# Shorter tail for the last batch: the final state product, group-norm apply, gating and output moved to VectorE, the output projection split into two PSUM banks and two stores, and convolution steps re-spaced

A Trainium2 kernel in raw Bass, reviewed for correctness before it was run.

## The reference

~~~python
import numpy as np
import jax
import jax.numpy as jnp
def _softmax(x, axis=-1):
    return jax.nn.softmax(x, axis=axis)
def _gelu(x):
    return jax.nn.gelu(x, approximate=True)
def _silu(x):
    return jax.nn.silu(x)
def _sigmoid(x):
    return jax.nn.sigmoid(x)
def _layernorm(x, axis=-1, eps=1e-05):
    m = jnp.mean(x, axis=axis, keepdims=True)
    v = jnp.var(x, axis=axis, keepdims=True)
    return (x - m) / jnp.sqrt(v + eps)
def _scatter_add(tgt, idx, src, axis=0):
    return tgt.at[idx].add(src)
def _segment_sum(src, seg, n):
    return jax.ops.segment_sum(src, seg, n)
kernel_name = 'mk_recurrent_d1_jaxref_r8_f67bcb'
def setup_inputs(seed: int=0):
    np.random.seed(seed)
    _w = jnp.asarray
    def _L0_attn_setup():
        import jax, jax.numpy as jnp
        import numpy as np
        DM, DS, KW, GROUPS = (128, 16, 4, 8)
        BATCH, SEQ = (4, 256)
        EPS = 1e-05
        def _layer_norm(x, g, b):
            mu = jnp.mean(x, axis=-1, keepdims=True)
            var = jnp.var(x, axis=-1, keepdims=True)
            return (x - mu) * jax.lax.rsqrt(var + EPS) * g + b
        def _group_norm(y_bcl, g, b):
            B_, C_, L_ = y_bcl.shape
            yg = y_bcl.reshape(B_, GROUPS, C_ // GROUPS, L_)
            mu = jnp.mean(yg, axis=(2, 3), keepdims=True)
            var = jnp.var(yg, axis=(2, 3), keepdims=True)
            yg = (yg - mu) * jax.lax.rsqrt(var + EPS)
            return yg.reshape(B_, C_, L_) * g[None, :, None] + b[None, :, None]
        def _forward(u, in_proj_w, conv_w, conv_b, out_proj_w, ln_g, ln_b, gn_g, gn_b, A_log, D):
            B_, L_, _ = u.shape
            h = _layer_norm(u, ln_g, ln_b)
            proj = jnp.einsum('bld,od->blo', h, in_proj_w)
            x = proj[..., 0 * DM:1 * DM]
            z = proj[..., 1 * DM:2 * DM]
            dt_raw = proj[..., 2 * DM:3 * DM]
            res = proj[..., 3 * DM:4 * DM]
            Bm = proj[..., 4 * DM:4 * DM + DS]
            Cm = proj[..., 4 * DM + DS:4 * DM + 2 * DS]
            sg = proj[..., 4 * DM + 2 * DS:4 * DM + 3 * DS]
            xc = jax.lax.conv_general_dilated(x.transpose(0, 2, 1), conv_w, window_strides=(1,), padding=[(KW - 1, 0)], feature_group_count=DM, dimension_numbers=('NCH', 'OIH', 'NCH'))
            xc = jax.nn.silu(xc + conv_b[None, :, None]).transpose(0, 2, 1)
            dt = jax.nn.softplus(dt_raw)
            A = -jnp.exp(A_log)
            def step(hstate, t_in):
                dt_t, B_t, C_t, sg_t, x_t = t_in
                dA = jnp.exp(dt_t[..., None] * A)
                hstate = dA * hstate + dt_t[..., None] * B_t[:, None, :] * x_t[..., None]
                y_t = jnp.sum(hstate * C_t[:, None, :], axis=-1)
                s_t = jnp.mean(hstate * jax.nn.sigmoid(sg_t)[:, None, :], axis=1)
                return (hstate, (y_t, s_t))
            tm = lambda a: jnp.swapaxes(a, 0, 1)
            h0 = jnp.zeros((B_, DM, DS), dtype=u.dtype)
            _, (ys, ss) = jax.lax.scan(step, h0, (tm(dt), tm(Bm), tm(Cm), tm(sg), tm(xc)))
            y = tm(ys) + xc * D
            s_seq = tm(ss)
            y = _group_norm(y.transpose(0, 2, 1), gn_g, gn_b).transpose(0, 2, 1)
            y = y * jax.nn.silu(z)
            out = jnp.einsum('blf,of->blo', jnp.concatenate([y, s_seq], axis=-1), out_proj_w)
            return out + res + u
        key = jax.random.key(seed)
        ks = jax.random.split(key, 8)
        proj_dim = 3 * DS + 4 * DM
        A_log = jnp.log(jnp.broadcast_to(jnp.arange(1, DS + 1, dtype=jnp.float32), (DM, DS)))
        return {'u': jax.random.normal(ks[0], (BATCH, SEQ, DM), dtype=jnp.float32), 'in_proj_w': jax.random.normal(ks[1], (proj_dim, DM), dtype=jnp.float32) / np.sqrt(DM), 'conv_w': jax.random.normal(ks[2], (DM, 1, KW), dtype=jnp.float32) / np.sqrt(KW), 'conv_b': jnp.zeros((DM,), dtype=jnp.float32), 'out_proj_w': jax.random.normal(ks[3], (DM, DS + DM), dtype=jnp.float32) / np.sqrt(DS + DM), 'ln_g': jnp.ones((DM,), dtype=jnp.float32), 'ln_b': jnp.zeros((DM,), dtype=jnp.float32), 'gn_g': jnp.ones((DM,), dtype=jnp.float32), 'gn_b': jnp.zeros((DM,), dtype=jnp.float32), 'A_log': A_log, 'D': jnp.ones((DM,), dtype=jnp.float32)}
    _L0_attn_in = _L0_attn_setup()
    def _L0_ffn_setup():
        import jax, jax.numpy as jnp
        import numpy as np
        TOP_K = 2
        key = jax.random.key(seed)
        ks = jax.random.split(key, 8)
        B, S, D = (2, 256, 128)
        N_r, N_s = (16, 2)
        u = jax.random.normal(ks[0], (B, S, D), dtype=jnp.float32)
        centroids = jax.random.normal(ks[1], (N_r, D), dtype=jnp.float32)
        expert_biases = jnp.zeros((N_r,), dtype=jnp.float32)
        Wr = jax.random.normal(ks[2], (N_r, D, D), dtype=jnp.float32) * (1.0 / np.sqrt(D))
        br = jax.random.normal(ks[3], (N_r, D), dtype=jnp.float32) * 0.01
        Ws = jax.random.normal(ks[4], (N_s, D, D), dtype=jnp.float32) * (1.0 / np.sqrt(D))
        bs = jax.random.normal(ks[5], (N_s, D), dtype=jnp.float32) * 0.01
        return {'u': u, 'centroids': centroids, 'expert_biases': expert_biases, 'Wr': Wr, 'br': br, 'Ws': Ws, 'bs': bs}
    _L0_ffn_in = _L0_ffn_setup()
    _d = {'L0_attn_u': _L0_attn_in['u'], 'L0_attn_in_proj_w': _L0_attn_in['in_proj_w'], 'L0_attn_conv_w': _L0_attn_in['conv_w'], 'L0_attn_conv_b': _L0_attn_in['conv_b'], 'L0_attn_out_proj_w': _L0_attn_in['out_proj_w'], 'L0_attn_ln_g': _L0_attn_in['ln_g'], 'L0_attn_ln_b': _L0_attn_in['ln_b'], 'L0_attn_gn_g': _L0_attn_in['gn_g'], 'L0_attn_gn_b': _L0_attn_in['gn_b'], 'L0_attn_A_log': _L0_attn_in['A_log'], 'L0_attn_D': _L0_attn_in['D'], 'L0_ffn_centroids': _L0_ffn_in['centroids'], 'L0_ffn_expert_biases': _L0_ffn_in['expert_biases'], 'L0_ffn_Wr': _L0_ffn_in['Wr'], 'L0_ffn_br': _L0_ffn_in['br'], 'L0_ffn_Ws': _L0_ffn_in['Ws'], 'L0_ffn_bs': _L0_ffn_in['bs']}
    _x0 = _d['L0_attn_u']
    _d['L0_attn_u'] = jax.random.normal(jax.random.fold_in(jax.random.key(seed), 1), (4, 512, 128), dtype=_x0.dtype)
    del _x0
    return _d
def reference(L0_attn_u, L0_attn_in_proj_w, L0_attn_conv_w, L0_attn_conv_b, L0_attn_out_proj_w, L0_attn_ln_g, L0_attn_ln_b, L0_attn_gn_g, L0_attn_gn_b, L0_attn_A_log, L0_attn_D, L0_ffn_centroids, L0_ffn_expert_biases, L0_ffn_Wr, L0_ffn_br, L0_ffn_Ws, L0_ffn_bs):
    def _L0_attn_ref(u, in_proj_w, conv_w, conv_b, out_proj_w, ln_g, ln_b, gn_g, gn_b, A_log, D):
        import jax, jax.numpy as jnp
        import numpy as np
        DM, DS, KW, GROUPS = (128, 16, 4, 8)
        BATCH, SEQ = (4, 256)
        EPS = 1e-05
        def _layer_norm(x, g, b):
            mu = jnp.mean(x, axis=-1, keepdims=True)
            var = jnp.var(x, axis=-1, keepdims=True)
            return (x - mu) * jax.lax.rsqrt(var + EPS) * g + b
        def _group_norm(y_bcl, g, b):
            B_, C_, L_ = y_bcl.shape
            yg = y_bcl.reshape(B_, GROUPS, C_ // GROUPS, L_)
            mu = jnp.mean(yg, axis=(2, 3), keepdims=True)
            var = jnp.var(yg, axis=(2, 3), keepdims=True)
            yg = (yg - mu) * jax.lax.rsqrt(var + EPS)
            return yg.reshape(B_, C_, L_) * g[None, :, None] + b[None, :, None]
        def _forward(u, in_proj_w, conv_w, conv_b, out_proj_w, ln_g, ln_b, gn_g, gn_b, A_log, D):
            B_, L_, _ = u.shape
            h = _layer_norm(u, ln_g, ln_b)
            proj = jnp.einsum('bld,od->blo', h, in_proj_w)
            x = proj[..., 0 * DM:1 * DM]
            z = proj[..., 1 * DM:2 * DM]
            dt_raw = proj[..., 2 * DM:3 * DM]
            res = proj[..., 3 * DM:4 * DM]
            Bm = proj[..., 4 * DM:4 * DM + DS]
            Cm = proj[..., 4 * DM + DS:4 * DM + 2 * DS]
            sg = proj[..., 4 * DM + 2 * DS:4 * DM + 3 * DS]
            xc = jax.lax.conv_general_dilated(x.transpose(0, 2, 1), conv_w, window_strides=(1,), padding=[(KW - 1, 0)], feature_group_count=DM, dimension_numbers=('NCH', 'OIH', 'NCH'))
            xc = jax.nn.silu(xc + conv_b[None, :, None]).transpose(0, 2, 1)
            dt = jax.nn.softplus(dt_raw)
            A = -jnp.exp(A_log)
            def step(hstate, t_in):
                dt_t, B_t, C_t, sg_t, x_t = t_in
                dA = jnp.exp(dt_t[..., None] * A)
                hstate = dA * hstate + dt_t[..., None] * B_t[:, None, :] * x_t[..., None]
                y_t = jnp.sum(hstate * C_t[:, None, :], axis=-1)
                s_t = jnp.mean(hstate * jax.nn.sigmoid(sg_t)[:, None, :], axis=1)
                return (hstate, (y_t, s_t))
            tm = lambda a: jnp.swapaxes(a, 0, 1)
            h0 = jnp.zeros((B_, DM, DS), dtype=u.dtype)
            _, (ys, ss) = jax.lax.scan(step, h0, (tm(dt), tm(Bm), tm(Cm), tm(sg), tm(xc)))
            y = tm(ys) + xc * D
            s_seq = tm(ss)
            y = _group_norm(y.transpose(0, 2, 1), gn_g, gn_b).transpose(0, 2, 1)
            y = y * jax.nn.silu(z)
            out = jnp.einsum('blf,of->blo', jnp.concatenate([y, s_seq], axis=-1), out_proj_w)
            return out + res + u
        return _forward(u, in_proj_w, conv_w, conv_b, out_proj_w, ln_g, ln_b, gn_g, gn_b, A_log, D)
    def _L0_ffn_ref(u, centroids, expert_biases, Wr, br, Ws, bs):
        import jax, jax.numpy as jnp
        import numpy as np
        TOP_K = 2
        N_r = centroids.shape[0]
        N_s = Ws.shape[0]
        raw_scores = jnp.einsum('bsd,ed->bse', u, centroids)
        s = jax.nn.softmax(raw_scores + expert_biases, axis=-1)
        topk_vals, topk_idx = jax.lax.top_k(s, TOP_K)
        g_topk = jnp.sum(jax.nn.one_hot(topk_idx, N_r, dtype=s.dtype) * topk_vals[..., None], axis=-2)
        xe = jnp.einsum('bsd,eod->bseo', u, Wr) + br
        routed = jnp.einsum('bse,bseo->bso', g_topk, xe)
        shared = (jnp.einsum('bsd,eod->bso', u, Ws) + jnp.sum(bs, axis=0)) / N_s
        return u + routed + shared
    x = L0_attn_u
    xn = _layernorm(x, axis=-1)
    s = _L0_attn_ref(xn, L0_attn_in_proj_w, L0_attn_conv_w, L0_attn_conv_b, L0_attn_out_proj_w, L0_attn_ln_g, L0_attn_ln_b, L0_attn_gn_g, L0_attn_gn_b, L0_attn_A_log, L0_attn_D)
    g = _silu(_L0_ffn_ref(xn, L0_ffn_centroids, L0_ffn_expert_biases, L0_ffn_Wr, L0_ffn_br, L0_ffn_Ws, L0_ffn_bs))
    x = x + s * g
    return x
_drawn_inputs = setup_inputs
def setup_inputs(seed=0):
    import zlib
    import numpy as np
    out = dict(_drawn_inputs(seed))
    spreads = {'L0_attn_conv_b': (0.0, 0.316),
     'L0_attn_ln_g': (1.0, 0.2),
     'L0_attn_ln_b': (0.0, 0.1),
     'L0_attn_gn_g': (1.0, 0.2),
     'L0_attn_gn_b': (0.0, 0.309),
     'L0_attn_D': (1.0, 0.6),
     'L0_ffn_expert_biases': (0.0, 0.702)}
    factors = {'L0_ffn_br': 8.0, 'L0_ffn_bs': 8.0}
    for name, (base, spread) in spreads.items():
        noise = np.random.default_rng([zlib.crc32(name.encode()), seed]).standard_normal(out[name].shape)
        drawn = base * np.exp(spread * noise) if base else spread * noise
        out[name] = jnp.asarray(drawn.astype(out[name].dtype))
    for name, factor in factors.items():
        out[name] = (out[name] * factor).astype(out[name].dtype)
    return out
~~~

## The kernel before

This version passed the check below.

Parts that the change does not touch are left out, as marked.

~~~python
from contextlib import ExitStack
import numpy as np
import concourse.bass as bass
from concourse import mybir
F32 = mybir.dt.float32
BF16 = mybir.dt.bfloat16
ALU = mybir.AluOpType
ACT = mybir.ActivationFunctionType
AX = mybir.AxisListType.X
B, L, D = 4, 512, 128
DS, KW, GN = 16, 4, 8
E = 16
TT = L // 128
NI = D // DS
NG = D // NI
NQ = 4
SP3 = 3
RING = 2 * NQ
DRING = 4
EPS = 1e-5
XP = L + KW - 1
C_ID, C_AVG, C_Y, C_S, C_B, C_G, C_END = np.cumsum([0, 128, 128, NQ * 32, 32, NQ * NI, E]).tolist()
W_DT, W_X, W_Z, W_SBC, W_CEN, W_END = np.cumsum([0] + [D] * 4 + [E]).tolist()
O_RES, O_Y, O_S, O_END = np.cumsum([0] + [D] * 3).tolist()
(V_CW, V_CB, V_LG, V_LB, V_GG, V_GB, V_D, V_BS, V_A, V_EB, V_END) = np.cumsum(
    [0, KW, 1, 1, 1, 1, 1, 1, 2, NG, E]).tolist()
def mamba_moe(nc, x, xT, const, vec, w_in, w_out, w_r, w_s, b_r, out, dt_moved, u_moved):
    with ExitStack() as ctx:
        def sb(name, shape, dt=F32):
            return ctx.enter_context(nc.sbuf_tensor(name, shape, dt))
        def pb(name):
            return ctx.enter_context(nc.psum_tensor(name, [128, L], F32))
        def sem(name):
            return ctx.enter_context(nc.semaphore(name))
# ... lines 35 to 86 left out
        sx_t = sb("sx_t", [128, L]); zl = sb("zl", [128, L]); sz_t = sb("sz_t", [128, L]); sg_t = sb("sg_t", [128, L])
        fv = sb("fv", [128, L]); sf_t = sb("sf_t", [128, L]); gf = sb("gf", [128, L])
        yv = sb("yv", [128, L]); sv = sb("sv", [128, L]); yn = sb("yn", [128, L]); yg = sb("yg", [128, L])
        gst = sb("gst", [128, 6]); gmv = sb("gmv", [128, 2]); gm = sb("gm", [128, 2])
        dm = sb("dm", [128, 1]); dm2 = sb("dm2", [128, 1]); gvar = sb("gvar", [128, 1]); gr = sb("gr", [128, 1])
        ga = sb("ga", [128, 1]); gma = sb("gma", [128, 1]); gc = sb("gc", [128, 1])
        o1 = sb("o1", [128, L]); o3 = sb("o3", [128, L])
        da = sb("da", [128, DRING, L])
        dbu = sb("dbu", [128, 2, L])
        hs = sb("hs", [128, RING, L])
        hc = sb("hc", [128, RING, L])
        xg = sb("xg", [128, 2, L])
        da_ps = pb("da_ps")
        u_ps = [pb("u_ps0"), pb("u_ps1")]
        g_ps = [pb("g_ps0")]*2
        f_ps = pb("f_ps")
        y_ps = pb("y_ps")
        s_ps = pb("s_ps")
        work = pb("work")
        work_b = work[:, :].bitcast(BF16)
        def bank(n, first):
            return first if isinstance(n, int) and n == 0 else work
        sxv, szv, sfv, sgv = sx_t[:, :], sz_t[:, :], sf_t[:, :], sg_t[:, :]
        names = """
        cst_in vec_in win_in wout_in wr_in ws_in br_in x0_in x_in xch_in
        set_dve set_act set_pool consts_ready
        ln_stats ln_mv ln1_log ln1_rstd ln1_shift xn_tok_rdy ln2_log ln2_rstd ln2_shift xh_tok_rdy
        pe_xn xn_ch_rdy pe_h h_ch_rdy
        pe_score rt_sc rt_mx rt_scm rt_exp rt_sum rt_rcp rt_pr rt_top rt_top2 rt_rest rt_gate rt_hi rt_res rt_mid rt_lo
        pe_gparts g_parts_rdy br_hi br_mid br_lo br_left
        pe_dt sp_pos sp_abs sp_exp sp_ln dtv_rdy pe_x xpad_rdy cv_a cv_b cv_c cv_rdy sx_e sx_l sx_rdy xc_rdy uv_rdy
        dt_hi dt_res dt_mid dt_lo u_hi u_res u_mid u_lo dt_parts_out u_parts_out dt_parts_rdy u_parts_rdy
        pe_z zl_rdy sz_e sz_l sz_rdy zs_rdy pe_sg sg_e sg_l sgs_rdy bc_rows_rdy b_row_rdy c_row_rdy
        dt_bc da_rdy u_bc dbu_rdy scan_done hc_rdy means_done sums_done
        g_bc xg_rdy ffn_done
        fv_rdy sf_e sf_l sf_rdy gf_rdy yv_rdy sv_rdy gn_stats gn_mv pe_gmu gn_mu gn_dm gn_dm2 pe_gvar gn_var
        gn_log gn_rstd gn_a gn_ma gn_c yn_rdy yg_rdy pe_out o1_rdy o2_rdy o3_rdy out_done
        """.split()
        S = {n: sem(n) for n in names}
        def cols(b):
            return bass.ts(b, L)
        def slot(b):
            return bass.ts(b % 2, L)
        def stepno(b, g):
            return b * NG + (g + 1)
        def ahead(b, g, k):
            return (b, g + k) if g + k < NG else (b + 1, g + k - NG)
        def isfirst(b):
            return isinstance(b, int) and b == 0
        def wait_apart(eng, *pairs):
            pairs = [(name, val if isinstance(val, int) else eng.compute_val(val)) for name, val in pairs]
            eng.wait_ge(S["set_dve"], 1)
            for name, val in pairs:
                eng.wait_ge(S[name], val)
        block = ctx.enter_context(nc.Block())
        @block.sync
        def _(eng):
            eng.dma_start(x_tok[:, 0:TT, :], x[0].rearrange("(t p) d -> p t d", p=128)).then_inc(S["x0_in"], 16)
            eng.dma_start(vecs[:, :], vec).then_inc(S["vec_in"], 16)
            eng.dma_start(cst[:, :], const).then_inc(S["cst_in"], 16)
            eng.dma_start(win[:, :], w_in).then_inc(S["win_in"], 16)
            eng.dma_start(ws[:, :, :], w_s).then_inc(S["ws_in"], 16)
            for b in range(1, B):
                eng.dma_start(x_tok[:, b * TT:(b + 1) * TT, :],
                              x[b].rearrange("(t p) d -> p t d", p=128)).then_inc(S["x_in"], 16)
            eng.dma_start(wr[:, :, :], w_r).then_inc(S["wr_in"], 16)
            eng.dma_start(br[:, :], b_r).then_inc(S["br_in"], 16)
            eng.dma_start(wout[:, :], w_out).then_inc(S["wout_in"], 16)
            eng.dma_start(x_ch[:, :], xT).then_inc(S["xch_in"], 16)
            def parts_out(n, src, moved, out_rdy, parts):
                for s, part in enumerate(parts):
                    wait_apart(eng, (part, n + 1))
                    eng.dma_start(moved[:, 32 * s:32 * s + 32, cols(n)], src[:, s, :]).then_inc(S[out_rdy], 16)
            def parts_in(n, dst, moved, out_rdy, rdy):
                wait_apart(eng, (out_rdy, 16 * SP3 * (n + 1)))
                eng.dma_start(dst[:, :, slot(n)], moved[:, :, cols(n)].rearrange("j r t -> r j t")).then_inc(S[rdy], 16)
            def bc_spread(n):
                wait_apart(eng, ("bc_rows_rdy", n + 1))
                for dst, lo, rdy in ((b_row, 16, "b_row_rdy"), (c_row, 48, "c_row_rdy")):
                    eng.dma_start(dst[:, slot(n)], bc_rows[lo:lo + DS, :].unsqueeze(1).to_broadcast(
                        [DS, NI, L])).then_inc(S[rdy], 16)
            DT = ("dt_hi", "dt_mid", "dt_lo")
            U = ("u_hi", "u_mid", "u_lo")
            def moves(n):
                if isfirst(n):
                    bc_spread(n)
                parts_out(n, dt3, dt_moved, "dt_parts_out", DT)
                if not isfirst(n):
                    bc_spread(n)
                parts_in(n, dt_parts, dt_moved, "dt_parts_out", "dt_parts_rdy")
                parts_out(n, u3, u_moved, "u_parts_out", U)
                parts_in(n, u_parts, u_moved, "u_parts_out", "u_parts_rdy")
            def store(b):
                wait_apart(eng, ("o3_rdy", b + 1))
                eng.dma_start(out[:, cols(b)], o3[:, :]).then_inc(S["out_done"], 16)
            moves(0)
            moves(1)
            with eng.Fori(1, B - 1) as b:
                moves(b + 1)
                store(b - 1)
            store(B - 2)
            store(B - 1)
            eng.wait_ge(S["out_done"], 16 * B)
        @block.vector
        def _(dve):
            def inc(ins, name):
                ins.then_inc(S[name], 1)
            dve.memset(eps_t[:, :], EPS)
            dve.memset(eps2_t[:, :], EPS * EPS)
            dve.memset(one_t[:, :], 1.0)
            dve.memset(top2[:, :, :], -1.0)
            inc(dve.memset(xpad[:, :].rearrange("p (b t) -> p b t", b=B)[:, :, 0:KW - 1], 0.0), "set_dve")
            def ln_stats(k, lo, hi):
                for t in range(lo * TT, hi * TT):
                    last = dve.bn_stats(st1[:, t, :], x_tok[:, t, :])
                inc(last, "ln_stats")
                wait_apart(dve, ("ln_stats", k))
                for t in range(lo * TT, hi * TT):
                    last = dve.bn_aggr(mv1[:, t, :], st1[:, t, :])
                inc(last, "ln_mv")
            def shifts(k, lo, hi):
                tok = slice(lo * TT, hi * TT)
# ... lines 209 to 260 left out
            def rt14(n):
                dve.wait_ge(S["rt_mid"], n + 1)
                inc(dve.tensor_tensor(gate3[:, :, 2, :], gres[:, :, :], gate3[:, :, 1, :], ALU.subtract), "rt_lo")
            def conv(n, k):
                src = xpad[:, bass.ds(n * XP + k, L)]
                dve.wait_ge(S[("cv_a", "cv_b", "cv_c")[k - 1]], n + 1)
                if k == 3 and not isfirst(n):
                    dve.wait_ge(S["xc_rdy"], n)
                a, b = (cv0, cv1) if k % 2 else (cv1, cv0)
                inc(dve.scalar_tensor_tensor(b[:, :], src, v(V_CW + k), a[:, :], ALU.mult, ALU.add),
                    ("cv_b", "cv_c", "cv_rdy")[k - 1])
            def inputs(b, g):
                dve.wait_ge(S["u_bc"], stepno(b, g))
                if g == 0:
                    dve.wait_ge(S["b_row_rdy"], 16 * (b + 1))
                if not (isfirst(b) and g < 2):
                    dve.wait_ge(S["scan_done"], stepno(b, g) - 2)
                inc(dve.tensor_tensor(dbu[:, g % 2, :], u_ps[g % 2][:, :], b_row[:, slot(b)], ALU.mult), "dbu_rdy")
            def scan(b, g):
                dve.wait_ge(S["da_rdy"], stepno(b, g))
                dve.wait_ge(S["dbu_rdy"], stepno(b, g))
                if not (isfirst(b) and g < RING):
                    dve.wait_ge(S["hc_rdy"], stepno(b, g) - RING)
                    dve.wait_ge(S["sums_done"], b * NQ + g // NQ - 1)
                inc(dve.tensor_tensor_scan(hs[:, g % RING, :], da[:, g % DRING, :], dbu[:, g % 2, :], 0.0,
                                           ALU.mult, ALU.add), "scan_done")
            def gated(b, e):
                dve.wait_ge(S["g_bc"], stepno(b, e))
                if not (isfirst(b) and e < 2):
                    dve.wait_ge(S["ffn_done"], stepno(b, e) - 2)
                inc(dve.tensor_tensor(xg[:, e % 2, :], g_ps[e % 2][:, :], xn_ch[:, cols(b)], ALU.mult), "xg_rdy")
            def y_sum(b):
                dve.wait_ge(S["sums_done"], NQ * b + NQ)
                dve.wait_ge(S["xc_rdy"], b + 1)
                if not isfirst(b):
                    dve.wait_ge(S["yn_rdy"], b)
                inc(dve.scalar_tensor_tensor(yv[:, :], xc[:, slot(b)], v(V_D), y_ps[:, :], ALU.mult, ALU.add), "yv_rdy")
            def s_sum(b):
                dve.wait_ge(S["means_done"], NQ * b + NQ)
                dve.wait_ge(S["sgs_rdy"], b + 1)
                if not isfirst(b):
                    dve.wait_ge(S["pe_out"], b)
                inc(dve.tensor_tensor(sv[:, :], s_ps[:, :], sgs[:, slot(b)], ALU.mult), "sv_rdy")
            def gn1(b):
                dve.wait_ge(S["yv_rdy"], b + 1)
                inc(dve.bn_stats(gst[:, :], yv[:, :]), "gn_stats")
            def gn2(b):
                wait_apart(dve, ("gn_stats", b + 1))
                inc(dve.bn_aggr(gmv[:, :], gst[:, :]), "gn_mv")
            def gn3(b):
                dve.wait_ge(S["pe_gmu"], b + 1)
                inc(dve.tensor_copy(gm[:, :], y_ps[:, 0:2]), "gn_mu")
            def gn4(b):
                dve.wait_ge(S["gn_mu"], b + 1)
                inc(dve.tensor_tensor(dm[:, :], gmv[:, 0:1], gm[:, 0:1], ALU.subtract), "gn_dm")
                dve.wait_ge(S["gn_dm"], b + 1)
                inc(dve.tensor_tensor(dm2[:, :], dm[:, :], dm[:, :], ALU.mult), "gn_dm2")
            def gn5(b):
                dve.wait_ge(S["pe_gvar"], b + 1)
                inc(dve.tensor_tensor(gvar[:, :], y_ps[:, 0:1], gm[:, 1:2], ALU.add), "gn_var")
            def gn6(b):
                dve.wait_ge(S["gn_rstd"], b + 1)
                inc(dve.tensor_tensor(ga[:, :], gr[:, :], v(V_GG), ALU.mult), "gn_a")
                dve.wait_ge(S["gn_a"], b + 1)
                inc(dve.tensor_tensor(gma[:, :], gm[:, 0:1], ga[:, :], ALU.mult), "gn_ma")
                dve.wait_ge(S["gn_ma"], b + 1)
                inc(dve.tensor_tensor(gc[:, :], v(V_GB), gma[:, :], ALU.subtract), "gn_c")
            def plus_u(b):
                dve.wait_ge(S["pe_out"], b + 1)
                if not isfirst(b):
                    dve.wait_ge(S["o3_rdy"], b)
                inc(dve.tensor_tensor(o1[:, :], work[:, :], xn_ch[:, cols(b)], ALU.add), "o1_rdy")
            def sequence(b, before, after):
                n = b + 1
                for g in range(NG):
                    if g < NG - 1 or after:
                        inputs(*ahead(b, g, 1))
                    if before:
                        if g == 2:
                            s_sum(b - 1)
                        if g == 3:
                            gn1(b - 1)
                        if g == 4:
                            gn2(b - 1)
                        if g == 5:
                            gn3(b - 1)
                        if g == 6:
                            gn5(b - 1)
                        if g == 7:
                            gn6(b - 1)
                    if after:
                        if g == 5:
                            conv(n, 2)
                        if g == 6:
                            conv(n, 3)
                            rt1(n)
                        if g == 9:
                            rt4(n)
                        if g == 10:
                            rt7(n)
                        if g == 11:
                            rt10(n)
                        if g == 12:
                            rt13(n)
                    scan(b, g)
                    if before:
                        if g == 5:
                            gn4(b - 1)
                    if after:
                        if g == 4:
                            conv(n, 1)
                        if g == 6:
                            rt2(n)
                        if g == 9:
                            rt5(n)
                        if g == 10:
                            rt8(n)
                        if g == 11:
                            rt11(n)
                        if g == 12:
                            rt14(n)
                    gated(b, g)
                    if before:
                        if g == 2:
                            y_sum(b - 1)
                        if g == 11:
                            plus_u(b - 1)
                    if after:
                        if g == 6:
                            rt3(n)
                        if g == 9:
                            rt6(n)
                        if g == 10:
                            rt9(n)
                        if g == 11:
                            rt12(n)
            dve.wait_ge(S["x0_in"], 16)
            ln_stats(1, 0, 1)
            dve.wait_ge(S["vec_in"], 16)
            dve.tensor_tensor(bias_sh[:, :], v(V_BS), v(V_BS + 1), ALU.add).then_inc(S["set_dve"], 1)
            dve.wait_ge(S["cst_in"], 16)
            dve.tensor_copy(sel_ch[:, :, :, :], cst[:, C_B:C_B + NQ * NI].rearrange(
                "p (q i) -> p q i", q=NQ).unsqueeze(2).to_broadcast([128, NQ, DS, NI]))
            dve.tensor_copy(ident_b[:, :], ident).then_inc(S["consts_ready"], 1)
# ... lines 405 to 421 left out
            dve.wait_ge(S["ws_in"], 16)
            dve.tensor_tensor(wsum[:, :], ws[:, 0, :], ws[:, 1, :], ALU.add).then_inc(S["set_dve"], 1)
            dve.wait_ge(S["set_dve"], 3)
            dve.scalar_tensor_tensor(wsum[:, :], wsum[:, :], 0.5, ident, ALU.mult, ALU.add).then_inc(
                S["consts_ready"], 1)
            dve.tensor_scalar(bias_sh[:, :], bias_sh[:, :], 0.5, None, ALU.mult).then_inc(S["set_dve"], 1)
            conv(0, 1)
            conv(0, 2)
# ... lines 430 to 449 left out
            rt7(0)
            dve.wait_ge(S["u_res"], 1)
            inc(dve.tensor_copy(u3[:, 1, :], ur[:, :]), "u_mid")
            rt8(0)
            dve.wait_ge(S["u_mid"], 1)
            inc(dve.tensor_tensor(u3[:, 2, :], ur[:, :], u3[:, 1, :], ALU.subtract), "u_lo")
            for rt in (rt9, rt10, rt11, rt12, rt13, rt14):
                rt(0)
            shifts(2, 1, B)
            inputs(0, 0)
            sequence(0, False, True)
            with dve.Fori(1, B - 1) as b:
                sequence(b, True, True)
            sequence(B - 1, True, False)
            b = B - 1
            for piece in (s_sum, y_sum, gn1, gn2, gn3, gn4, gn5, gn6, plus_u):
                piece(b)
        @block.scalar
        def _(act):
            def go(name, dst, src, func, **kw):
                act.activation(dst, src, func, **kw).then_inc(S[name], 1)
            def sigmoid(part, n, names, t, src):
                if part == 0:
                    go(names[0], t, src, ACT.Exp, scale=-1.0)
                elif part == 1:
                    act.wait_ge(S[names[0]], n + 1)
                    go(names[1], t, t, ACT.Ln, bias=one_t[:, :])
                else:
                    act.wait_ge(S[names[1]], n + 1)
                    go(names[2], src, t, ACT.Exp, scale=-1.0)
            def rstd(n, need, mid, done, var, t):
                act.wait_ge(S[need], n + 1)
                go(mid, t, var, ACT.Ln, bias=eps_t[:, :])
# ... lines 483 to 490 left out
            def ln1(n):
                act.wait_ge(S["ln1_shift"], 1 if isfirst(n) else 2)
                if not isfirst(n):
                    act.wait_ge(S["pe_xn"], n)
                normed(xn_tok, n, r1, nm1, "xn_tok_rdy")
            def ln2(n):
                act.wait_ge(S["ln2_shift"], 1 if isfirst(n) else 2)
                if not isfirst(n):
                    act.wait_ge(S["pe_h"], n)
# ... lines 500 to 528 left out
            def f_out(b):
                act.wait_ge(S["ffn_done"], stepno(b, E - 1))
                act.wait_ge(S["set_dve"], 4)
                if not isfirst(b):
                    act.wait_ge(S["gf_rdy"], b)
                go("fv_rdy", fv[:, :], f_ps[:, :], ACT.Identity, bias=bias_sh[:, :])
            SX = ("sx_e", "sx_l", "sx_rdy")
# ... lines 536 to 541 left out
            def zl_out(n):
                act.wait_ge(S["pe_z"], n + 1)
                if not isfirst(n):
                    act.wait_ge(S["zs_rdy"], n)
                go("zl_rdy", zl[:, :], work[:, :], ACT.Copy)
            def szp(part, n):
# ... lines 548 to 554 left out
            def sfp(part, b):
                if part == 0:
                    act.wait_ge(S["fv_rdy"], b + 1)
                    if not isfirst(b):
                        act.wait_ge(S["gf_rdy"], b)
                sigmoid(part, b, ("sf_e", "sf_l", "sf_rdy"), sfv, fv[:, :] if part == 0 else sfv)
            def bc_out(n):
# ... lines 562 to 580 left out
            def decay(b, g):
                act.wait_ge(S["dt_bc"], stepno(b, g))
                if not (isfirst(b) and g < DRING):
                    act.wait_ge(S["scan_done"], stepno(b, g) - DRING)
                go("da_rdy", da[:, g % DRING, :], da_ps[:, :], ACT.Exp, scale=a_neg[:, g:g + 1])
            def gn_apply(b):
                act.wait_ge(S["gn_c"], b + 1)
                act.wait_ge(S["yv_rdy"], b + 1)
                if not isfirst(b):
                    act.wait_ge(S["yg_rdy"], b)
                go("yn_rdy", yn[:, :], yv[:, :], ACT.Identity, scale=ga[:, :], bias=gc[:, :])
            def hi_dt(n):
# ... lines 593 to 687 left out
            sgp(1, 0)
            zl_out(0)
            g_parts_out(0)
            act.wait_ge(S["set_act"], 2)
            decay(0, 0)
            decay(0, 1)
            sgp(2, 0)
            sequence(0, False, True)
            with act.Fori(1, B - 1) as b:
                sequence(b, True, True)
            sequence(B - 1, True, False)
            f_out(B - 1)
            for part in range(3):
                sfp(part, B - 1)
            rstd(B - 1, "gn_var", "gn_log", "gn_rstd", gvar[:, :], gr[:, :])
            gn_apply(B - 1)
        @block.gpsimd
        def _(pool):
            def tt(name, dst, a, b, op):
                pool.tensor_tensor(dst, a, b, op).then_inc(S[name], 1)
            def outputs(b, g):
                waits = [("scan_done", stepno(b, g))]
                if g == 0:
                    waits.append(("c_row_rdy", 16 * (b + 1)))
                if not (isfirst(b) and g < RING):
                    waits.append(("sums_done", b * NQ + g // NQ - 1))
                wait_apart(pool, *waits)
                tt("hc_rdy", hc[:, g % RING, :], hs[:, g % RING, :], c_row[:, slot(b)], ALU.mult)
            def softplus(n):
                wait_apart(pool, ("sp_pos", n + 1), ("sp_ln", n + 1),
                           *([] if isfirst(n) else [("u_lo", n)]))
                tt("dtv_rdy", dtv[:, :], spp[:, :], sp[:, :], ALU.add)
            def dt_split(n, k):
                pool.wait_ge(S[("dt_hi", "dt_mid")[k]], n + 1)
                if k == 0:
                    tt("dt_res", dtr[:, :], dtv[:, :], dt3[:, 0, :], ALU.subtract)
                else:
                    tt("dt_lo", dt3[:, 2, :], dtr[:, :], dt3[:, 1, :], ALU.subtract)
            def u_split(n, k):
                pool.wait_ge(S[("u_hi", "u_mid")[k]], n + 1)
                if k == 0:
                    tt("u_res", ur[:, :], uv[:, :], u3[:, 0, :], ALU.subtract)
                else:
                    tt("u_lo", u3[:, 2, :], ur[:, :], u3[:, 1, :], ALU.subtract)
            def x_silu(n):
                wait_apart(pool, ("sx_rdy", n + 1), ("cv_rdy", n + 1))
                tt("xc_rdy", xc[:, slot(n)], cv1[:, :], sxv, ALU.mult)
            def x_dt(n):
                wait_apart(pool, ("xc_rdy", n + 1), ("dtv_rdy", n + 1))
                tt("uv_rdy", uv[:, :], dtv[:, :], xc[:, slot(n)], ALU.mult)
            def z_silu(n):
                wait_apart(pool, ("sz_rdy", n + 1))
                tt("zs_rdy", zs[:, slot(n)], zl[:, :], szv, ALU.mult)
            def f_silu(b):
                pool.wait_ge(S["sf_rdy"], b + 1)
                if not isfirst(b):
                    pool.wait_ge(S["o2_rdy"], b)
                tt("gf_rdy", gf[:, :], fv[:, :], sfv, ALU.mult)
            def y_gate(b):
                wait_apart(pool, ("yn_rdy", b + 1), ("zs_rdy", b + 1),
                           *([] if isfirst(b) else [("pe_out", b)]))
                tt("yg_rdy", yg[:, :], yn[:, :], zs[:, slot(b)], ALU.mult)
            def times_g(b):
                pool.wait_ge(S["o1_rdy"], b + 1)
                pool.wait_ge(S["gf_rdy"], b + 1)
                tt("o2_rdy", o1[:, :], o1[:, :], gf[:, :], ALU.mult)
            def plus_x(b):
                wait_apart(pool, ("o2_rdy", b + 1), ("xch_in", 16),
                           *([] if isfirst(b) else [("out_done", 16 * b)]))
                tt("o3_rdy", o3[:, :], o1[:, :], x_ch[:, cols(b)], ALU.add)
            def sequence(b, before, after):
                n = b + 1
                for g in range(NG):
                    outputs(b, g)
                    if before:
                        if g == 3:
                            f_silu(b - 1)
                        if g == 7:
                            y_gate(b - 1)
                        if g == 12:
                            times_g(b - 1)
                        if g == 14:
                            plus_x(b - 1)
                    if g == 5:
                        z_silu(b)
                    if after:
                        if g == 4:
                            softplus(n)
                        if g == 6:
                            dt_split(n, 0)
                            x_silu(n)
                        if g == 7:
                            dt_split(n, 1)
                            x_dt(n)
                        if g == 8:
                            u_split(n, 0)
                        if g == 9:
                            u_split(n, 1)
            dt_split(0, 0)
            dt_split(0, 1)
            sequence(0, False, True)
            with pool.Fori(1, B - 1) as b:
                sequence(b, True, True)
            sequence(B - 1, True, False)
            f_silu(B - 1)
            y_gate(B - 1)
            times_g(B - 1)
            plus_x(B - 1)
        @block.tensor
        def _(pe):
            def flip(n, src, rdy, after, done, first=work):
                pe.wait_ge(S[rdy], n + 1)
                after()
                for t in range(TT):
                    mm = pe.transpose(bank(n, first)[:, t * 128:(t + 1) * 128], src[:, t, :], ident)
                mm.then_inc(S[done], 1)
            def project(n, w, after, done, first=work):
                after()
                pe.matmul(bank(n, first)[:, :], win[:, w:w + D], h_ch[:, cols(n)], start=True, stop=True).then_inc(S[done], 1)
            def last(name, count):
                def wait():
                    pe.wait_ge(S[name], count)
                return wait
# ... lines 811 to 818 left out
            def gate_parts(n, after):
# ... lines 820 to 824 left out
                mm.then_inc(S["pe_gparts"], 1)
            def spread(b, g, ps, parts, now):
                q, j = divmod(g, NQ)
                if isfirst(b) and g < NQ:
# ... lines 829 to 834 left out
            def spread_dt(b, g):
# ... lines 836 to 843 left out
                if not (isfirst(b) and g < 1):
                    pe.wait_ge(S["da_rdy"], stepno(b, g) - 1)
                spread(b, g, da_ps[:, :], dt_parts, dt3).then_inc(S["dt_bc"], 1)
            def spread_u(b, g):
                if isfirst(b):
# ... lines 849 to 855 left out
                if not (isfirst(b) and g < 2):
                    pe.wait_ge(S["dbu_rdy"], stepno(b, g) - 2)
                spread(b, g, u_ps[g % 2][:, :], u_parts, u3).then_inc(S["u_bc"], 1)
            def spread_gate(b, e):
                wait_apart(pe, *([("g_parts_rdy", b + 1)] if e == 0 else []),
                           *([] if isfirst(b) and e < 1 else [("xg_rdy", stepno(b, e) - 1)]))
                pe.matmul(g_ps[e % 2][:, :], sel_ex[:, e, :], g_parts[:, slot(b)], start=True, stop=True).then_inc(S["g_bc"], 1)
            def expert(b, e):
                pe.wait_ge(S["xg_rdy"], stepno(b, e))
                mm = pe.matmul(f_ps[:, :], wr[:, e, :], xg[:, e % 2, :], start=False, stop=(e == E - 1))
                mm.then_inc(S["ffn_done"], 1)
            def shared_tokens(b):
                if not isfirst(b):
                    pe.wait_ge(S["fv_rdy"], b)
                pe.matmul(f_ps[:, :], wsum[:, :], xn_ch[:, cols(b)], start=True, stop=False)
            def gated_biases(b):
                if isfirst(b):
                    pe.wait_ge(S["br_lo"], 1)
                for k in range(SP3):
                    pe.matmul(f_ps[:, :], br_parts[:, k, :], g_parts[:, slot(b)], start=False, stop=False)
            def state_mean(b, q):
                pe.wait_ge(S["scan_done"], b * NG + NQ * (q + 1))
                if q == 0 and not isfirst(b):
                    pe.wait_ge(S["sv_rdy"], b)
                for j in range(NQ):
                    tile = slice(32 * j, 32 * j + 32)
                    mm = pe.matmul(s_ps[tile, :], sel_s, hs[:, (NQ * q + j) % RING, :],
                                   start=(q == 0), stop=(q == NQ - 1))
                mm.then_inc(S["means_done"], 1)
            def state_sum(b, q):
                pe.wait_ge(S["hc_rdy"], b * NG + NQ * (q + 1))
                if q == 0 and not isfirst(b):
                    pe.wait_ge(S["gn_var"], b)
                for j in range(NQ):
                    tile = slice(32 * j, 32 * j + 32)
                    mm = pe.matmul(y_ps[tile, :], sel_y[:, q, :], hc[:, (NQ * q + j) % RING, :],
                                   start=(q == 0), stop=(q == NQ - 1))
                mm.then_inc(S["sums_done"], 1)
            def gn_mean(b):
                pe.wait_ge(S["gn_mv"], b + 1)
                pe.matmul(y_ps[:, 0:2], g_avg, gmv[:, :], start=True, stop=True).then_inc(S["pe_gmu"], 1)
            def gn_spread(b):
                pe.wait_ge(S["gn_mu"], b + 1)
                pe.wait_ge(S["gn_dm2"], b + 1)
                pe.matmul(y_ps[:, 0:1], g_avg, dm2[:, :], start=True, stop=True).then_inc(S["pe_gvar"], 1)
            def out_res(b, after):
                after()
                if isfirst(b):
                    pe.wait_ge(S["wout_in"], 16)
                pe.matmul(work[:, :], wout[:, O_RES:O_RES + D], h_ch[:, cols(b)], start=True, stop=False)
            def out_s(b):
                pe.wait_ge(S["sv_rdy"], b + 1)
                pe.matmul(work[:, :], wout[:, O_S:O_S + D], sv[:, :], start=False, stop=False)
            def out_y(b):
                pe.wait_ge(S["yg_rdy"], b + 1)
                pe.matmul(work[:, :], wout[:, O_Y:O_Y + D], yg[:, :], start=False, stop=True).then_inc(S["pe_out"], 1)
            def sequence(b, before, after):
                n = b + 1
# ... lines 914 to 968 left out
            project(0, W_DT, nothing, "pe_dt", da_ps)
            scores(0, last("xn_ch_rdy", 1))
            project(0, W_SBC, nothing, "pe_sg", y_ps)
            pe.wait_ge(S["consts_ready"], 3)
            pe.wait_ge(S["wr_in"], 16)
            shared_tokens(0)
            project(0, W_Z, last("xn_ch_rdy", 1), "pe_z")
            spread_dt(0, 0)
            spread_u(0, 0)
            gate_parts(0, last("zl_rdy", 1))
            spread_dt(0, 1)
            spread_gate(0, 0)
            spread_u(0, 1)
            sequence(0, False, True)
            with pe.Fori(1, B - 1) as b:
                sequence(b, True, True)
            sequence(B - 1, True, False)
            expert(B - 1, E - 1)
            state_mean(B - 1, NQ - 1)
            out_res(B - 1, last("o1_rdy", B - 1))
            state_sum(B - 1, NQ - 1)
            out_s(B - 1)
            gn_mean(B - 1)
            gn_spread(B - 1)
            out_y(B - 1)
def kernel(**inputs):
    import concourse.bacc as bacc
    from concourse.bass_utils import run_bass_kernel_spmd
    a = {k: np.asarray(val) for k, val in inputs.items()}
    x = np.ascontiguousarray(a["L0_attn_u"])
    def f(v):
        return np.asarray(v, np.float32)
    p = np.arange(128)
    const = np.zeros((128, C_END), np.float32)
    const[:, C_ID:C_ID + 128] = np.eye(128)
    const[:, C_AVG:C_AVG + 128] = (p[:, None] // DS == p[None, :] // DS) / (D // GN)
    for q in range(NQ):
        const[p, C_Y + 32 * q + NI * q + p % NI] = 1.0
        for s in range(NQ):
            for i in range(NI):
# ... lines 1009 to 1030 left out
    arrays = {
        "x": x, "xT": x.reshape(B * L, D).T, "const": const, "vec": vec, "w_in": w_in, "w_out": w_out,
        "w_r": a["L0_ffn_Wr"].transpose(2, 0, 1), "w_s": a["L0_ffn_Ws"].transpose(2, 0, 1), "b_r": np.tile(a["L0_ffn_br"], (SP3, 1)),
# ... lines 1034 to 1036 left out
    args = [nc.dram_tensor(f"in_{k}", val.shape, mybir.dt.from_np(val.dtype), kind="ExternalInput").ap()
            for k, val in arrays.items()]
    args.append(nc.dram_tensor("out_ch", (D, B * L), F32, kind="ExternalOutput").ap())
    args += [nc.dram_tensor(name, (NQ, SP3 * 32, B * L), BF16, kind="Internal").ap() for name in ("dt_moved", "u_moved")]
# ... lines 1041 to 1044 left out
~~~

## The change

The change shortens the serial chain after the last scan of the last batch. VectorE forms the last `hc` tile and takes over group-norm apply, the z gate and the final combine, while GpSimd prepares `xn*gf + x` in `o1` beforehand. The output projection is split into two column halves in two PSUM banks, so VectorE can drain and SyncE can store one half while TensorE finishes the other. In the steady loop, two convolution steps move.

~~~diff
--- before.py
+++ after.py
@@ -15,8 +15,9 @@
 NG = D // NI
 NQ = 4
 SP3 = 3
 RING = 2 * NQ
+HALVES = (slice(0, L // 2), slice(L // 2, L))
 DRING = 4
 EPS = 1e-5
 XP = L + KW - 1
 C_ID, C_AVG, C_Y, C_S, C_B, C_G, C_END = np.cumsum([0, 128, 128, NQ * 32, 32, NQ * NI, E]).tolist()
@@ -102,8 +103,9 @@
         f_ps = pb("f_ps")
         y_ps = pb("y_ps")
         s_ps = pb("s_ps")
         work = pb("work")
+        LAST_BANKS = (work, g_ps[0])
         work_b = work[:, :].bitcast(BF16)
         def bank(n, first):
             return first if isinstance(n, int) and n == 0 else work
         sxv, szv, sfv, sgv = sx_t[:, :], sz_t[:, :], sf_t[:, :], sg_t[:, :]
@@ -116,12 +118,12 @@
         pe_gparts g_parts_rdy br_hi br_mid br_lo br_left
         pe_dt sp_pos sp_abs sp_exp sp_ln dtv_rdy pe_x xpad_rdy cv_a cv_b cv_c cv_rdy sx_e sx_l sx_rdy xc_rdy uv_rdy
         dt_hi dt_res dt_mid dt_lo u_hi u_res u_mid u_lo dt_parts_out u_parts_out dt_parts_rdy u_parts_rdy
         pe_z zl_rdy sz_e sz_l sz_rdy zs_rdy pe_sg sg_e sg_l sgs_rdy bc_rows_rdy b_row_rdy c_row_rdy
-        dt_bc da_rdy u_bc dbu_rdy scan_done hc_rdy means_done sums_done
+        dt_bc da_rdy u_bc dbu_rdy scan_done hc_rdy last_hc_rdy means_done sums_done
         g_bc xg_rdy ffn_done
         fv_rdy sf_e sf_l sf_rdy gf_rdy yv_rdy sv_rdy gn_stats gn_mv pe_gmu gn_mu gn_dm gn_dm2 pe_gvar gn_var
-        gn_log gn_rstd gn_a gn_ma gn_c yn_rdy yg_rdy pe_out o1_rdy o2_rdy o3_rdy out_done
+        gn_log gn_rstd gn_a gn_ma gn_c yn_rdy yg_rdy pe_out o1_rdy o2_rdy gfx_rdy rest_rdy o3_rdy out_done
         """.split()
         S = {n: sem(n) for n in names}
         def cols(b):
             return bass.ts(b, L)
@@ -184,10 +186,12 @@
             with eng.Fori(1, B - 1) as b:
                 moves(b + 1)
                 store(b - 1)
             store(B - 2)
-            store(B - 1)
-            eng.wait_ge(S["out_done"], 16 * B)
+            for k, half in enumerate(HALVES):
+                eng.wait_ge(S["o3_rdy"], B + k)
+                eng.dma_start(out[:, (B - 1) * L:][:, half], o3[:, half]).then_inc(S["out_done"], 16)
+            eng.wait_ge(S["out_done"], 16 * (B + 1))
         @block.vector
         def _(dve):
             def inc(ins, name):
                 ins.then_inc(S[name], 1)
@@ -283,8 +287,12 @@
                     dve.wait_ge(S["hc_rdy"], stepno(b, g) - RING)
                     dve.wait_ge(S["sums_done"], b * NQ + g // NQ - 1)
                 inc(dve.tensor_tensor_scan(hs[:, g % RING, :], da[:, g % DRING, :], dbu[:, g % 2, :], 0.0,
                                            ALU.mult, ALU.add), "scan_done")
+            def last_output():
+                b, g = B - 1, NG - 1
+                dve.wait_ge(S["scan_done"], stepno(b, g))
+                inc(dve.tensor_tensor(hc[:, g % RING, :], hs[:, g % RING, :], c_row[:, slot(b)], ALU.mult), "last_hc_rdy")
             def gated(b, e):
                 dve.wait_ge(S["g_bc"], stepno(b, e))
                 if not (isfirst(b) and e < 2):
                     dve.wait_ge(S["ffn_done"], stepno(b, e) - 2)
@@ -349,9 +357,9 @@
                         if g == 7:
                             gn6(b - 1)
                     if after:
                         if g == 5:
-                            conv(n, 2)
+                            conv(n, 1)
                         if g == 6:
                             conv(n, 3)
                             rt1(n)
                         if g == 9:
@@ -366,10 +374,8 @@
                     if before:
                         if g == 5:
                             gn4(b - 1)
                     if after:
-                        if g == 4:
-                            conv(n, 1)
                         if g == 6:
                             rt2(n)
                         if g == 9:
                             rt5(n)
@@ -378,15 +384,19 @@
                         if g == 11:
                             rt11(n)
                         if g == 12:
                             rt14(n)
+                    if not after and g == NG - 1:
+                        last_output()
                     gated(b, g)
                     if before:
                         if g == 2:
                             y_sum(b - 1)
                         if g == 11:
                             plus_u(b - 1)
                     if after:
+                        if g == 5:
+                            conv(n, 2)
                         if g == 6:
                             rt3(n)
                         if g == 9:
                             rt6(n)
@@ -461,10 +471,22 @@
             with dve.Fori(1, B - 1) as b:
                 sequence(b, True, True)
             sequence(B - 1, True, False)
             b = B - 1
-            for piece in (s_sum, y_sum, gn1, gn2, gn3, gn4, gn5, gn6, plus_u):
+            for piece in (y_sum, gn1, gn2, s_sum, gn3, gn4, gn5, gn6):
                 piece(b)
+            dve.wait_ge(S["gn_c"], b + 1)
+            inc(dve.tensor_scalar(yn[:, :], yv[:, :], ga[:, :], gc[:, :], ALU.mult, ALU.add), "yn_rdy")
+            dve.wait_ge(S["yn_rdy"], b + 1)
+            dve.wait_ge(S["zs_rdy"], b + 1)
+            inc(dve.tensor_tensor(yg[:, :], yn[:, :], zs[:, slot(b)], ALU.mult), "yg_rdy")
+            dve.wait_ge(S["gf_rdy"], b + 1)
+            for k, (ps, half) in enumerate(zip(LAST_BANKS, HALVES)):
+                dve.wait_ge(S["pe_out"], b + 1 + k)
+                inc(dve.tensor_tensor(o3[:, half], ps[:, half], gf[:, half], ALU.mult), "o2_rdy")
+                dve.wait_ge(S["o2_rdy"], b + 1 + k)
+                dve.wait_ge(S["rest_rdy"], 1)
+                inc(dve.tensor_tensor(o3[:, half], o3[:, half], o1[:, half], ALU.add), "o3_rdy")
         @block.scalar
         def _(act):
             def go(name, dst, src, func, **kw):
                 act.activation(dst, src, func, **kw).then_inc(S[name], 1)
@@ -699,9 +721,8 @@
             f_out(B - 1)
             for part in range(3):
                 sfp(part, B - 1)
             rstd(B - 1, "gn_var", "gn_log", "gn_rstd", gvar[:, :], gr[:, :])
-            gn_apply(B - 1)
         @block.gpsimd
         def _(pool):
             def tt(name, dst, a, b, op):
                 pool.tensor_tensor(dst, a, b, op).then_inc(S[name], 1)
@@ -757,9 +778,10 @@
                 tt("o3_rdy", o3[:, :], o1[:, :], x_ch[:, cols(b)], ALU.add)
             def sequence(b, before, after):
                 n = b + 1
                 for g in range(NG):
-                    outputs(b, g)
+                    if g < NG - 1 or after:
+                        outputs(b, g)
                     if before:
                         if g == 3:
                             f_silu(b - 1)
                         if g == 7:
@@ -789,11 +811,14 @@
             with pool.Fori(1, B - 1) as b:
                 sequence(b, True, True)
             sequence(B - 1, True, False)
             f_silu(B - 1)
-            y_gate(B - 1)
-            times_g(B - 1)
-            plus_x(B - 1)
+            b = B - 1
+            pool.wait_ge(S["gf_rdy"], b + 1)
+            pool.wait_ge(S["o3_rdy"], b)
+            tt("gfx_rdy", o1[:, :], xn_ch[:, cols(b)], gf[:, :], ALU.mult)
+            pool.wait_ge(S["gfx_rdy"], 1)
+            tt("rest_rdy", o1[:, :], o1[:, :], x_ch[:, cols(b)], ALU.add)
         @block.tensor
         def _(pe):
             def flip(n, src, rdy, after, done, first=work):
                 pe.wait_ge(S[rdy], n + 1)
@@ -882,9 +907,13 @@
                     mm = pe.matmul(s_ps[tile, :], sel_s, hs[:, (NQ * q + j) % RING, :],
                                    start=(q == 0), stop=(q == NQ - 1))
                 mm.then_inc(S["means_done"], 1)
             def state_sum(b, q):
-                pe.wait_ge(S["hc_rdy"], b * NG + NQ * (q + 1))
+                if not isinstance(b, int) or (b, q) != (B - 1, NQ - 1):
+                    pe.wait_ge(S["hc_rdy"], b * NG + NQ * (q + 1))
+                else:
+                    pe.wait_ge(S["hc_rdy"], B * NG - 1)
+                    pe.wait_ge(S["last_hc_rdy"], 1)
                 if q == 0 and not isfirst(b):
                     pe.wait_ge(S["gn_var"], b)
                 for j in range(NQ):
                     tile = slice(32 * j, 32 * j + 32)
@@ -982,16 +1011,25 @@
             sequence(0, False, True)
             with pe.Fori(1, B - 1) as b:
                 sequence(b, True, True)
             sequence(B - 1, True, False)
+            state_sum(B - 1, NQ - 1)
             expert(B - 1, E - 1)
             state_mean(B - 1, NQ - 1)
-            out_res(B - 1, last("o1_rdy", B - 1))
-            state_sum(B - 1, NQ - 1)
-            out_s(B - 1)
-            gn_mean(B - 1)
-            gn_spread(B - 1)
-            out_y(B - 1)
+            b = B - 1
+            pe.wait_ge(S["o1_rdy"], b)
+            pe.wait_ge(S["xg_rdy"], stepno(b, E - 1))
+            for ps, half in zip(LAST_BANKS, HALVES):
+                pe.matmul(ps[:, half], wout[:, O_RES:O_RES + D], h_ch[:, b * L:][:, half], start=True, stop=False)
+            gn_mean(b)
+            pe.wait_ge(S["sv_rdy"], B)
+            for ps, half in zip(LAST_BANKS, HALVES):
+                pe.matmul(ps[:, half], wout[:, O_S:O_S + D], sv[:, half], start=False, stop=False)
+            gn_spread(b)
+            pe.wait_ge(S["yg_rdy"], B)
+            for ps, half in zip(LAST_BANKS, HALVES):
+                pe.matmul(ps[:, half], wout[:, O_Y:O_Y + D], yg[:, half], start=False, stop=True).then_inc(
+                    S["pe_out"], 1)
 def kernel(**inputs):
     import concourse.bacc as bacc
     from concourse.bass_utils import run_bass_kernel_spmd
     a = {k: np.asarray(val) for k, val in inputs.items()}
~~~

## The check

The check is the build for the chip, then a run in the instruction-level simulator with its race detector on. The run must end, and the outputs must be finite and agree with the reference within bounds. The ways it can end:

A. it passes
B. a data race: two accesses to the same memory (SBUF, PSUM or DRAM) that nothing orders, a PSUM bank conflict among them
C. a semaphore race: a wait that different increments can meet, or an increment or clear that is not ordered with a wait and can change what the wait sees
D. deadlock or hang: instructions wait on each other for ever, whether the build finds the cycle, the simulator stops, or the run times out
E. NaN or inf turns up in an output or on the way
F. wrong values: finite, but they differ from the reference by more than the check allows
G. a read of memory that was never written or still holds another tile's data, or an access out of bounds
H. the build refuses the kernel: no space, an operand or instruction that the hardware rules do not allow, or a check of the builder such as low-precision accumulation
I. the chip stops the program with an error

## The review, before the run

Numbers use B=4, NG=16, NQ=4, so the last batch is b=3.

**`hc`, last tile.** `last_output` writes slot 15%8=7.
- The old tile was written by GpSimd `outputs(3,7)` and read by `state_sum(3,1)`. `scan(3,15)` earlier waits `sums_done` ≥ 3·4+3−1 = 14 and `hc_rdy` ≥ 56, so both are finished.
- `c_row` is covered through `hc_rdy`, because GpSimd waited on `c_row_rdy` at g=0.
- GpSimd now makes 63 `hc_rdy` increments. `state_sum(3,3)` waits `B * NG - 1` = 63 plus `last_hc_rdy` ≥ 1. Safe.

**PSUM.**
- `work` was last read by `plus_u(2)`, and PE waits `o1_rdy` ≥ 3.
- `g_ps[0]` was last read by `gated(3,15)`, and PE waits `xg_rdy` ≥ 64.
- The halves sit in different banks, so VectorE reading `work` does not meet PE writing `g_ps[0]`.
- Each bank has one start and one accumulation group. `pe_out` reaches 4 and 5, matching `b + 1 + k`.
- `gn_mean` writes `y_ps` only after `gn_mv`, hence after `y_sum`. Safe.

**Semaphores with a second producer.**
- `yn_rdy`: `y_sum(3)` waits 3 before VectorE adds the fourth.
- `yg_rdy`: ordered through `pe_out` ≥ 3 in `plus_u(2)`.
- `o2_rdy`: `f_silu(3)` waits 3 before giving `gf_rdy` 4, which VectorE awaits.
- `o3_rdy`: GpSimd waits 3 before `rest_rdy`, which VectorE awaits.
- `out_done`: three full stores and two halves give 80 = 16·(B+1). All match.

**`yn`, `yg`, `sv`.** `plus_u(2)` waits `pe_out` ≥ 3, which follows the old reads of `yg` and `yn`. `s_sum` waits `pe_out` itself. Safe.

**`o1`.** GpSimd overwrites it after `o3_rdy` ≥ 3, so `plus_x(2)` has finished reading. VectorE reads it after `rest_rdy`. Safe.

**Order and deadlock.** PE runs state_sum, expert, state_mean, out_res, gn_mean, out_s, gn_spread, out_y. VectorE runs y_sum, gn1, gn2, s_sum, gn3 to gn6, apply, gate. Every wait points to earlier work, so there is no cycle. The convolution steps keep their order and their semaphores.

**Numerics.** `ps*gf + (xn*gf + x)` equals `(ps+xn)*gf + x`. The group-norm apply is the same affine on `yv`.

**`o3`: least trust.** There is a single `o3` buffer.
- `store(2)` reads all of it: `eng.dma_start(out[:, cols(b)], o3[:, :])`, completing at `out_done` = 48.
- Before the change, the next writer was `plus_x(3)`, which carried `("out_done", 16 * b)`, that is ≥ 48.
- `plus_x(3)` is now gone. The new writer is VectorE: `inc(dve.tensor_tensor(o3[:, half], ps[:, half], gf[:, half], ALU.mult), "o2_rdy")`.
- Its waits are `gf_rdy` ≥ 4 and `pe_out` ≥ 4 or 5, on top of the group-norm chain. None depends on `out_done`.
- GpSimd's `pool.wait_ge(S["o3_rdy"], b)` shows only that `o3` was filled for batch 2, not that the DMA finished reading it. `rest_rdy` is also awaited only after the first write.
- The last `out_done` wait on GpSimd is `plus_x(2)`'s ≥ 32, which covers stores 0 and 1. The only later one is SyncE's final wait for 80.
- The left-out VectorE parts are routing and set-up code, an unlikely place for this wait.

So the read by `store(2)` and VectorE's write to the same SBUF bytes have no happens-before path. In time the gap is probably comfortable: `plus_x(2)` issues at g=14, and the tail's group norm, `rstd` and projection come before the write. Values would then come out right, but a detector that follows semaphore order reports it. The cure is `dve.wait_ge(S["out_done"], 16 * b)` before the final loop.

Chances: A 9%, B 80%, C 5%, D 2%, E 0.5%, F 1.5%, G 0.5%, H 1%, I 0.5%.

Forecast: B

## The result

The version failed with a data race.

~~~text
RaceCondition: Single-core race (core 0)
WRITE(o3) without proper synchronization with prior op READ(o3) that updates out_done to 48, but this WRITE only waited on out_done >= 32. The prior op is SDMA packets on HWDGE queue of SP (qSPDynamicHW) engines 0,1,2,3,4,5,6,7,8,9,10,11,12,13,14,15 (#54 on engine 0).
Prior Instruction I-200 :  SP DMACopy wait:S[o3_rdy]>=3 out=[dt.float32@out_ch_set+1024:[[2048, 128], [1, 512]]] in=[dt.float32@o3_set:[[512, 128], [1, 512]]] queue=qSPDynamicHW mode=Copy oob_is_err=True cce_op=AluOpType.bypass single_packet=False ant_dge_precooked=True  update:S[out_done]+=16
Current Instruction I-1171 : DVE TensorTensor wait:S[pe_out]>=4 out=[dt.float32@o3_set:[[512, 128], [1, 256]]] in=[dt.float32@work_set:[[512, 128], [1, 256]], dt.float32@gf_set:[[512, 128], [1, 256]]] op=AluOpType.mult  update:S[o2_rdy]++1
~~~

## The repair

A later version passed the same check. Against the failing version:

~~~diff
--- before.py
+++ after.py
@@ -474,18 +474,19 @@
             b = B - 1
             for piece in (y_sum, gn1, gn2, s_sum, gn3, gn4, gn5, gn6):
                 piece(b)
             dve.wait_ge(S["gn_c"], b + 1)
             inc(dve.tensor_scalar(yn[:, :], yv[:, :], ga[:, :], gc[:, :], ALU.mult, ALU.add), "yn_rdy")
             dve.wait_ge(S["yn_rdy"], b + 1)
             dve.wait_ge(S["zs_rdy"], b + 1)
             inc(dve.tensor_tensor(yg[:, :], yn[:, :], zs[:, slot(b)], ALU.mult), "yg_rdy")
             dve.wait_ge(S["gf_rdy"], b + 1)
+            dve.wait_ge(S["out_done"], 16 * b)
             for k, (ps, half) in enumerate(zip(LAST_BANKS, HALVES)):
                 dve.wait_ge(S["pe_out"], b + 1 + k)
                 inc(dve.tensor_tensor(o3[:, half], ps[:, half], gf[:, half], ALU.mult), "o2_rdy")
                 dve.wait_ge(S["o2_rdy"], b + 1 + k)
                 dve.wait_ge(S["rest_rdy"], 1)
                 inc(dve.tensor_tensor(o3[:, half], o3[:, half], o1[:, half], ALU.add), "o3_rdy")
         @block.scalar
         def _(act):
             def go(name, dst, src, func, **kw):
~~~

## Why

**The buffer and its old guard.** `o3` is a single SBUF buffer, filled once per batch and read out by SyncE. For batch 2 the reader is `store(B - 2)`, which waits `("o3_rdy", b + 1)`, that is 3. It then issues `eng.dma_start(out[:, cols(b)], o3[:, :]).then_inc(S["out_done"], 16)`. That is the third store, so its completion raises `out_done` from 32 to 48.

Before the change, the next writer of `o3` was `plus_x(3)` on GpSimd. Its wait list contained `[("out_done", 16 * b)]`, that is 48. The change deletes `plus_x(B - 1)` and moves the write to VectorE:

`inc(dve.tensor_tensor(o3[:, half], ps[:, half], gf[:, half], ALU.mult), "o2_rdy")`

The `out_done` wait did not move with it.

**The message.**
- The prior instruction reads 512 columns of `o3_set` and writes `out_ch_set+1024`. Since 1024 = 2·512, this is `store(2)`. Its `wait:S[o3_rdy]>=3` agrees.
- The current instruction is a DVE multiply of 256 columns from `work_set` and `gf_set`, with `wait:S[pe_out]>=4`. That is the k=0 trip, because `b + 1 + k` = 4 and the first entry of `LAST_BANKS` is `work`.

**Where 32 comes from.** VectorE waits `gf_rdy` ≥ 4. GpSimd gives the fourth `gf_rdy` in the tail's `f_silu(B - 1)`. In program order that follows `plus_x(2)`, which waited `out_done` ≥ 16·2 = 32. Nothing later before VectorE's write waits for more.

The new GpSimd line `pool.wait_ge(S["o3_rdy"], b)` proves only that batch 2's `o3` was filled. The message states the same shortfall: "this WRITE only waited on out_done >= 32", against 48.

**The repair.** One line is added before the loop over the halves: `dve.wait_ge(S["out_done"], 16 * b)`. With b=3 it waits for 48.
- The value is sufficient. The two half stores that also raise `out_done` need `o3_rdy` ≥ 4, which VectorE gives only after this wait. So 48 can come only from stores 0, 1 and 2, all complete.
- The wait stands before the loop, so it covers both halves and both in-place adds.
- It adds no cycle, because `store(2)` needs `plus_x(2)` and SyncE's earlier moves and stores, none of which waits for VectorE's tail. The repaired version passed.

The line restores the missing order between the DMA's read and VectorE's write. It is a cure, not a way of silencing the check.

**What has nothing to do with it.** The repair leaves `last_output`, `last_hc_rdy`, the moved convolution steps, the two-bank projection, the `s_sum` reordering, the half stores and the final `16 * (B + 1)` wait as they were.

**What is not settled.** The failing run shows no output values, so it is not known whether bytes were overwritten before the DMA read them. The report names only the first half. The second half lacked the same order by the code, but no run reported it separately. The cost of the added wait is not shown.

## On a chip

The hazard is real on a chip: the Trainium skill's "Trainium Architecture — The Big Picture" says that engines run independently and that unsynchronised access to the same memory is a hazard. If the DMA of `store(2)` were late, batch 2's output columns could receive batch 3's product or result. By the code a long chain of last-batch work lies between the two, so a clash may be rare; no chip run or timing is shown.

## The review in hindsight

The review named the cause, the two instructions and the letter. The deciding step was to ask which wait the deleted writer had carried: "`plus_x(3)` is now gone. The new writer is VectorE", followed by going through that writer's waits and finding none on `out_done`.

It also refused the tempting substitute. It saw that `pool.wait_ge(S["o3_rdy"], b)` shows that the buffer was filled, not that the DMA had finished reading it.

Its count of the last inherited value, "`plus_x(2)`'s ≥ 32", is the number in the tool's message. The wait it proposed is the repair's line, and it placed it where the repair does. Its remark that the values would probably come out right was neither confirmed nor refuted by the runs. One sentence is loose: "None depends on `out_done`" does not hold of `gf_rdy`, which carries the 32 that the review counts further on.

## What to carry to other kernels

When a write to a buffer moves to another engine, list every wait of the deleted writer and find each one again at the new writer, above all the wait for the previous store to finish reading. A "ready" semaphore that lets a DMA start does not show that the DMA has finished; look for a wait for the full count on its completion semaphore, and check that no other DMA in flight on that semaphore can make up the count. Compute the highest count the new writer inherits through other engines and compare it with the count after the last outstanding read, here 32 against 48.
